# A change to a kernel

A Trainium2 kernel in Tile for eight cores. Each change is traced through the code before it is run; then its result is given, and at the end why.

## The inputs

From the reference program:

~~~python
kernel_name = 'mk_seq_preln_d1_jaxref_r4_85e362'
_drawn_inputs = setup_float32
def setup_float32(seed: int=0):
    np.random.seed(seed)
    _w = jnp.asarray
    def _L0_attn_setup():
        import jax, jax.numpy as jnp
        import numpy as np
        B, S, D, H = (2, 512, 256, 16)
        HD = D // H
        key = jax.random.key(0)
        ks = jax.random.split(key, 5)
        return {'x': jax.random.normal(ks[0], (B, S, D), dtype=jnp.float32), 'qkv_w': jax.random.normal(ks[1], (3 * D, D), dtype=jnp.float32) * (1.0 / np.sqrt(D)), 'qkv_b': jax.random.normal(ks[2], (3 * D,), dtype=jnp.float32) * 0.02, 'proj_w': jax.random.normal(ks[3], (D, D), dtype=jnp.float32) * (1.0 / np.sqrt(D)), 'proj_b': jax.random.normal(ks[4], (D,), dtype=jnp.float32) * 0.02}
    _L0_attn_in = _L0_attn_setup()
    def _L0_ffn_setup():
        import jax, jax.numpy as jnp
        import numpy as np
        FP8_MAX = 448.0
        key = jax.random.key(0)
        k_x, k_w, k_b = jax.random.split(key, 3)
        B, S, IN, OUT = (4, 2048, 256, 256)
        x = jax.random.normal(k_x, (B, S, IN), dtype=jnp.float32)
        w_fp32 = jax.random.normal(k_w, (OUT, IN), dtype=jnp.float32)
        weight_fp8 = w_fp32.astype(jnp.float8_e4m3fn).astype(jnp.float32)
        bias = jax.random.normal(k_b, (OUT,), dtype=jnp.float32)
        input_scale = jnp.ones((1,), dtype=jnp.float32)
        weight_scale = jnp.ones((1,), dtype=jnp.float32)
        return {'x': x, 'weight_fp8': weight_fp8, 'bias': bias, 'input_scale': input_scale, 'weight_scale': weight_scale}
    _L0_ffn_in = _L0_ffn_setup()
    _d = {'L0_attn_x': _L0_attn_in['x'], 'L0_attn_qkv_w': _L0_attn_in['qkv_w'], 'L0_attn_qkv_b': _L0_attn_in['qkv_b'], 'L0_attn_proj_w': _L0_attn_in['proj_w'], 'L0_attn_proj_b': _L0_attn_in['proj_b'], 'L0_ffn_weight_fp8': _L0_ffn_in['weight_fp8'], 'L0_ffn_bias': _L0_ffn_in['bias'], 'L0_ffn_input_scale': _L0_ffn_in['input_scale'], 'L0_ffn_weight_scale': _L0_ffn_in['weight_scale']}
    _x0 = _d['L0_attn_x']
    _d['L0_attn_x'] = jax.random.normal(jax.random.fold_in(jax.random.key(0), 1), (16, 512, 256), dtype=_x0.dtype)
    del _x0
    return _d
def setup_float32(seed=0):
    import zlib
    import numpy as np
    out = dict(_drawn_inputs(seed))
    spreads = {}
    factors = {}
    for name, (base, spread) in spreads.items():
        noise = np.random.default_rng([zlib.crc32(name.encode()), seed]).standard_normal(out[name].shape)
        drawn = base * np.exp(spread * noise) if base else spread * noise
        out[name] = jnp.asarray(drawn.astype(out[name].dtype))
    for name, factor in factors.items():
        out[name] = (out[name] * factor).astype(out[name].dtype)
    return out
def setup_inputs():
    return {k: jnp.asarray(v).astype(jnp.bfloat16) for k, v in setup_float32(0).items()}
~~~

## The kernel

This version passes the check below.

~~~python
from contextlib import ExitStack
import numpy as np
import concourse.bass as bass
from concourse import mybir
from concourse.masks import make_identity
F32 = mybir.dt.float32
I32 = mybir.dt.int32
BF16 = mybir.dt.bfloat16
ALU = mybir.AluOpType
ACTF = mybir.ActivationFunctionType
P = 128
S = 512
D = 256
H = 16
NB = 2
NT = S // P
GROUPS = [list(range(8))]
CHUNKS = [(0, 0, 2), (0, 2, 2), (1, 0, 2), (1, 2, 1), (1, 3, 1)]
def input_shard_spec():
    return {"L0_attn_x": (("core_a", "core_b", "hbm"), None, None)}
def kernel(tc, ins, outs):
    nc = tc.nc
    eng = mybir.EngineType
    with ExitStack() as es:
        const = es.enter_context(tc.sbuf_pool(name="const", bufs=1))
        every = [const.tile([P, 8, nq * D], BF16, name=f"every{c}") for c, (_, _, nq) in enumerate(CHUNKS)]
        cc = es.enter_context(
            tc.collective(replica_groups=GROUPS, shared_outs=[e[:] for e in every], sems=len(CHUNKS))
        )
        es.enter_context(tc.manual_schedule(engines={eng.PE, eng.Activation, eng.DVE, eng.Pool}))
        body(tc, nc, es, const, ins, outs[0], every, cc)
def body(tc, nc, es, const, ins, out, every, cc):
    work = es.enter_context(tc.sbuf_pool(name="work", bufs=2))
    small = es.enter_context(tc.sbuf_pool(name="small", bufs=4))
    ptp = es.enter_context(tc.sbuf_pool(name="ptp", bufs=6))
    psS = es.enter_context(tc.psum_pool(name="psS", bufs=3))
    psO = es.enter_context(tc.psum_pool(name="psO", bufs=1))
    psM = es.enter_context(tc.psum_pool(name="psM", bufs=1))
    x_d = ins["L0_attn_x"]
    bt = const.tile([P, P], BF16, name="bt")
    nc.vector.memset(bt[:], 0.0)
    x_sb = [const.tile([P, NT, D], BF16, name=f"x{b}") for b in range(NB)]
    wqkv = const.tile([P, 6, D], BF16, name="wqkv")
    wp = const.tile([P, 2, D], BF16, name="wp")
    wf = const.tile([P, 2, D], BF16, name="wf")
    w_d = ins["L0_attn_qkv_w"].rearrange("(c p) d -> p c d", p=P)
    xr = [x_d[b].rearrange("(p t) d -> p t d", p=P) for b in range(NB)]
    qb = ins["L0_attn_qkv_b"]
    nc.sync.dma_start(out=x_sb[0][:, 0:2, :], in_=xr[0][:, 0:2, :])
    nc.scalar.dma_start(out=wqkv[:, 0:4:2, :], in_=w_d[:, 0:4:2, :])
    nc.scalar.dma_start(out=wqkv[:, 1:4:2, :], in_=w_d[:, 1:4:2, :])
    nc.sync.dma_start(out=x_sb[0][:, 2:4, :], in_=xr[0][:, 2:4, :])
    nc.scalar.dma_start(out=wqkv[:, 4:6, :], in_=w_d[:, 4:6, :])
    for par in range(2):
        nc.sync.dma_start(
            out=bt[par:4:2, :].rearrange("G (i e) -> G i e", i=4)[:, :, 16 * par : 16 * par + 16],
            in_=qb[0:D].rearrange("(G i q e) -> q G i e", G=2, i=4, q=2)[par],
        )
    nc.sync.dma_start(out=bt[32:36, :], in_=qb[D : 3 * D].rearrange("(k p) -> k p", p=P))
    nc.sync.dma_start(out=wp[:], in_=ins["L0_attn_proj_w"].rearrange("(c p) d -> p c d", p=P))
    nc.sync.dma_start(out=wf[:], in_=ins["L0_ffn_weight_fp8"].rearrange("(c p) d -> p c d", p=P))
    pb_row = const.tile([1, 2, D], BF16, name="pb_row")
    nc.sync.dma_start(out=pb_row[:, 0, :], in_=ins["L0_attn_proj_b"].rearrange("(o d) -> o d", o=1))
    nc.sync.dma_start(out=pb_row[:, 1, :], in_=ins["L0_ffn_bias"].rearrange("(o d) -> o d", o=1))
    sc_in = const.tile([P, 2], BF16, name="sc_in")
    for i, n in enumerate(("L0_ffn_input_scale", "L0_ffn_weight_scale")):
        nc.sync.dma_start(out=sc_in[:, i : i + 1], in_=ins[n].rearrange("(o d) -> o d", o=1).to_broadcast([P, 1]))
    nc.sync.dma_start(out=x_sb[1][:], in_=xr[1])
    ident = const.tile([P, P], BF16, name="ident")
    make_identity(nc, ident[:])
    nhalf = const.tile([P, 8], F32, name="nhalf")
    nc.gpsimd.memset(nhalf[:], -0.5)
    zeros = const.tile([P, 272], BF16, name="zeros")
    nc.gpsimd.memset(zeros[:], 0.0)
    ones = const.tile([P, P], BF16, name="ones")
    nc.gpsimd.memset(ones[:], 1.0)
    wqT = const.tile([P, 2, 4, 4, 32], BF16, name="wqT")
    nc.vector.memset(wqT[:], 0.0)
    vaug = [const.tile([P, NT, H, 17], BF16, name=f"vaug{b}") for b in range(NB)]
    for b in range(NB):
        nc.vector.memset(vaug[b][:].rearrange("p t h i -> p (t h) i")[:, :, 16], 1.0)
    wkT = const.tile([P, 2, D], BF16, name="wkT")
    wvT = const.tile([P, 2, D], BF16, name="wvT")
    wpT = const.tile([P, 2, D], BF16, name="wpT")
    wfT = const.tile([P, 2, D], BF16, name="wfT")
    qT = [const.tile([P, 4, S], BF16, name=f"qT{b}") for b in range(NB)]
    kT = [const.tile([P, 2, S], BF16, name=f"kT{b}") for b in range(NB)]
    xn = [const.tile([P, NT, D], BF16, name=f"xn{b}") for b in range(NB)]
    xnT = [const.tile([P, 2, S], BF16, name=f"xnT{b}") for b in range(NB)]
    xb = [const.tile([P, NT, D], F32, name=f"xb{b}") for b in range(NB)]
    A = [const.tile([P, NT, D], BF16, name=f"A{b}") for b in range(NB)]
    R = const.tile([P, NB, 4, NT, 4], F32, name="R")
    bqk = const.tile([P, 36], F32, name="bqk")
    bv = const.tile([P, 2], BF16, name="bv")
    bias_bc = const.tile([P, 2, D], F32, name="bias_bc")
    cs = const.tile([P, 1], F32, name="cs")
    rin = const.tile([P, 1], F32, name="rin")
    def ps(pool, tag, shape, dt=F32):
        return pool.tile(shape, dt, name=tag, tag=tag)
    def norm_stats(srcs, mv):
        sts = [small.tile([P, 6], F32, name="st") for _ in srcs]
        for st, s in zip(sts, srcs):
            nc.vector.bn_stats(out=st[:], in_=s)
        for i, st in enumerate(sts):
            nc.vector.bn_aggr(out=mv[:, i, :], in_=st[:])
    def rstd(mv, rs, n):
        ve = small.tile([P, n], F32, name="ve")
        nc.vector.tensor_scalar_add(ve[:], mv[:, :, 1], 1e-5)
        nc.gpsimd.tensor_tensor(out=rs, in0=ve[:], in1=nhalf[:, :n], op=ALU.pow)
    mv0 = [const.tile([P, 2, 2], F32, name=f"mv0_{i}") for i in range(4)]
    rs0 = [const.tile([P, 2], F32, name=f"rs0_{i}") for i in range(4)]
    def ln_stats(b, hf):
        i = 2 * b + hf
        norm_stats([x_sb[b][:, 2 * hf + u, :] for u in range(2)], mv0[i])
        rstd(mv0[i], rs0[i][:], 2)
    def ln_norm(b, hf):
        i = 2 * b + hf
        for u in range(2):
            nc.vector.tensor_scalar(
                out=xn[b][:, 2 * hf + u, :], in0=x_sb[b][:, 2 * hf + u, :], scalar1=mv0[i][:, u, 0:1],
                scalar2=rs0[i][:, u : u + 1], op0=ALU.subtract, op1=ALU.mult,
            )
    def ln_norm_pool(b, hf):
        i = 2 * b + hf
        nm = const.tile([P, 2], F32, name=f"nm{i}")
        nc.gpsimd.tensor_tensor(out=nm[:], in0=mv0[i][:, :, 0], in1=rs0[i][:], op=ALU.mult)
        nc.gpsimd.tensor_scalar(out=nm[:], in0=nm[:], scalar1=-1.0, scalar2=0.0, op0=ALU.mult, op1=ALU.add)
        for u in range(2):
            nc.gpsimd.tensor_scalar(
                out=xn[b][:, 2 * hf + u, :], in0=x_sb[b][:, 2 * hf + u, :], scalar1=rs0[i][:, u : u + 1],
                scalar2=nm[:, u : u + 1], op0=ALU.mult, op1=ALU.add,
            )
    def ln_T(b, ts, pool, tag):
        pt = ps(pool, tag, [P, 2, len(ts) * P], BF16)
        for u, t in enumerate(ts):
            for k in range(2):
                nc.tensor.transpose(pt[:, k, u * P : (u + 1) * P], xn[b][:, t, k * P : (k + 1) * P], ident[:])
        nc.vector.tensor_copy(xnT[b][:, :, ts[0] * P : (ts[-1] + 1) * P], pt[:])
    def proj_mm(dst, b, w, c0, n):
        kind, g = w
        for k in range(2):
            lhsT = wqT[:, k, g].rearrange("p i e -> p (i e)") if kind == "q" else wkT[:, k, g * P : (g + 1) * P]
            nc.tensor.matmul(
                dst, lhsT=lhsT, rhs=xnT[b][:, k, c0 : c0 + n], start=(k == 0), stop=(k == 1), skip_group_check=True
            )
    def proj_dst(b, w, c0, n):
        kind, g = w
        return (qT if kind == "q" else kT)[b][:, g, c0 : c0 + n], (bqk[:, g : g + 1] if kind == "q" else bqk[:, 32 + g : 33 + g])
    def qk(b, items):
        pq = ps(psM, "m", [P, S])
        o = 0
        for w, c0, n in items:
            proj_mm(pq[:, o : o + n], b, w, c0, n)
            o += n
        o = 0
        for w, c0, n in items:
            dst, bias = proj_dst(b, w, c0, n)
            nc.vector.tensor_scalar_add(dst, pq[:, o : o + n], bias)
            o += n
    def vproj(b, hf, pool=psM, tag="m"):
        pv = ps(pool, tag, [P, 2, D])
        for u in range(2):
            for k in range(2):
                t = 2 * hf + u
                nc.tensor.matmul(
                    pv[:, u, :], lhsT=xnT[b][:, k, t * P : (t + 1) * P], rhs=wvT[:, k, :], start=(k == 0),
                    stop=(k == 1), skip_group_check=True,
                )
        nc.vector.tensor_copy(
            vaug[b][:, 2 * hf : 2 * hf + 2, :, 0:16], pv[:].rearrange("p t (h i) -> p t h i", i=16)
        )
    def w_T(pt, w, cs_):
        for k in range(2):
            for i, c in enumerate(cs_):
                nc.tensor.transpose(pt[:, k, i, :], w[:, c, k * P : (k + 1) * P], ident[:])
    def wpf_T():
        pt = ps(psM, "m", [P, 2, 2, 2, P], BF16)
        w_T(pt[:, 0], wp, (0, 1))
        w_T(pt[:, 1], wf, (0, 1))
        for i, wT in enumerate((wpT, wfT)):
            nc.vector.tensor_copy(wT[:].rearrange("p k e -> p (k e)"), pt[:, i].rearrange("p k c e -> p (k c e)"))
    rows = const.tile([1, 2, D], BF16, name="rows")
    rhi = const.tile([1, D], F32, name="rhi")
    def bias_rows():
        pv = ps(psM, "m", [1, D])
        for k in range(2):
            nc.tensor.matmul(pv[:], lhsT=bv[:, k : k + 1], rhs=wpT[:, k, :], start=(k == 0), stop=(k == 1))
        nc.vector.tensor_add(rhi[:], pv[:], pb_row[:, 0, :])
        nc.vector.tensor_copy(rows[:, 0, :], rhi[:])
        nc.vector.tensor_sub(rows[:, 1, :], rhi[:], rows[:, 0, :])
        sin32 = const.tile([P, 1], F32, name="sin32")
        nc.vector.tensor_copy(sin32[:], sc_in[:, 0:1])
        nc.vector.tensor_mul(cs[:], sc_in[:, 0:1], sc_in[:, 1:2])
        nc.vector.reciprocal(rin[:], sin32[:])
    def bias_all():
        pb = ps(psM, "m", [P, 2, D])
        for i, (lo, hi) in enumerate(((rows[:, 0, :], rows[:, 1, :]), (pb_row[:, 1, :], None))):
            nc.tensor.matmul(pb[:, i, :], lhsT=ones[0:1, :], rhs=lo, start=True, stop=hi is None, skip_group_check=True)
            if hi is not None:
                nc.tensor.matmul(pb[:, i, :], lhsT=ones[0:1, :], rhs=hi, start=False, stop=True, skip_group_check=True)
        nc.vector.tensor_copy(bias_bc[:], pb[:])
        for b in range(NB):
            nc.gpsimd.tensor_tensor(
                out=xb[b][:], in0=x_sb[b][:], in1=bias_bc[:, 0:1, :].to_broadcast([P, NT, D]), op=ALU.add
            )
    rounds = []
    for c, (b, q0, nq) in enumerate(CHUNKS):
        kn = 4 // nq
        for g in range(4):
            for k0 in range(0, NT, kn):
                rounds.append((c, b, q0, nq, g, list(range(k0, k0 + kn))))
    NR = len(rounds)
    s_tiles, p_tiles = {}, {}
    o_tile = [None]
    def scores(r):
        c, b, q0, nq, g, kts = rounds[r]
        ts = [ps(psS, "s", [P, 2, len(kts), nq * P]) for _ in range(2)]
        s_tiles[r] = ts
        for ki, kt in enumerate(kts):
            for j in range(4):
                nc.tensor.matmul(
                    ts[j // 2][:, j % 2, ki, :], lhsT=kT[b][32 * j : 32 * j + 32, g // 2, kt * P : (kt + 1) * P],
                    rhs=qT[b][32 * j : 32 * j + 32, g, q0 * P : (q0 + nq) * P], start=True, stop=True,
                    skip_group_check=True,
                )
    def exps(r):
        p_tiles[r] = []
        for t in s_tiles.pop(r):
            pT = ptp.tile(list(t.shape), BF16, name="pT", tag="pT")
            nc.scalar.activation(pT[:], t[:], ACTF.Exp, scale=0.25)
            p_tiles[r].append(pT)
    def pv(r):
        c, b, q0, nq, g, kts = rounds[r]
        if kts[0] == 0:
            o = ps(psO, "o", [P, nq, 4, 17])
            o_tile[0] = o
            nc.tensor.matmul(
                o[:].rearrange("p a b c -> p (a b c)"), lhsT=zeros[:, 0:P], rhs=zeros[:, 0 : nq * 68], start=True,
                stop=False, skip_group_check=True,
            )
        o = o_tile[0]
        pts = p_tiles.pop(r)
        for j in range(4):
            for ki, kt in enumerate(kts):
                for q in range(nq):
                    nc.tensor.matmul(
                        o[:, q, j, :], lhsT=pts[j // 2][:, j % 2, ki, q * P : (q + 1) * P],
                        rhs=vaug[b][:, kt, 8 * (g // 2) + 2 * j + g % 2, :], start=False, stop=(kt == NT - 1), skip_group_check=True,
                    )
        if kts[-1] == NT - 1:
            rr = R[:, b, g, q0 : q0 + nq, :]
            nc.vector.reciprocal(rr, o[:, :, :, 16])
            nc.vector.tensor_tensor(
                out=A[b][:, q0 : q0 + nq, P * (g // 2) : P * (g // 2) + P].rearrange("p t (j s i) -> p t j s i", s=2, i=16)[
                    :, :, :, g % 2, :
                ],
                in0=o[:, :, :, 0:16], in1=rr.unsqueeze(3).to_broadcast([P, nq, 4, 16]), op=ALU.mult,
            )
    def post(c):
        b, q0, nq = CHUNKS[c]
        n = nq * P
        aT = work.tile([P, 2, n], BF16, name=f"aT{nq}")
        x1 = work.tile([P, nq, D], F32, name=f"x1{nq}")
        x1b = work.tile([P, nq, D], F32, name=f"x1b{nq}")
        y = work.tile([P, nq, D], F32, name=f"y{nq}")
        cc_ = work.tile([P, nq, D], F32, name=f"c{nq}")
        xq = work.tile([P, nq, D], BF16, name=f"xq{nq}")
        xqT = work.tile([P, 2, n], BF16, name=f"xqT{nq}")
        res = const.tile([P, nq, D], BF16, name=f"res{c}")
        def transposes(src, t0):
            pt = ps(psM, "m", [P, 2, n], BF16)
            for u in range(nq):
                for k in range(2):
                    nc.tensor.transpose(pt[:, k, u * P : (u + 1) * P], src[:, t0 + u, k * P : (k + 1) * P], ident[:])
            return pt
        def linear(lT, wT):
            pp = ps(psM, "m", [P, nq, D])
            for u in range(nq):
                for k in range(2):
                    nc.tensor.matmul(
                        pp[:, u, :], lhsT=lT[:, k, u * P : (u + 1) * P], rhs=wT[:, k, :], start=(k == 0),
                        stop=(k == 1), skip_group_check=True,
                    )
            return pp
        def s1():
            pt = transposes(A[b], q0)
            nc.vector.tensor_copy(aT[:], pt[:])
        mv = small.tile([P, nq, 2], F32, name=f"mv{nq}")
        rs = small.tile([P, nq], F32, name=f"rs{nq}")
        rs2 = small.tile([P, nq], F32, name=f"rsb{nq}")
        def s2():
            pp = linear(aT, wpT)
            nc.vector.tensor_add(x1[:], pp[:], xb[b][:, q0 : q0 + nq, :])
            norm_stats([x1[:, u, :] for u in range(nq)], mv)
            rstd(mv, rs[:], nq)
            nc.gpsimd.tensor_tensor(
                out=x1b[:], in0=x1[:], in1=bias_bc[:, 1:2, :].to_broadcast([P, nq, D]), op=ALU.add
            )
        def s3():
            nc.vector.tensor_scalar_mul(rs2[:], rs[:], rin[:])
            for u in range(nq):
                nc.vector.tensor_scalar(
                    out=y[:, u, :], in0=x1[:, u, :], scalar1=mv[:, u, 0:1], scalar2=rs2[:, u : u + 1],
                    op0=ALU.subtract, op1=ALU.mult,
                )
            nc.vector.tensor_scalar(
                out=cc_[:].bitcast(I32), in0=y[:].bitcast(I32), scalar1=0x7F800000, scalar2=0x00400000,
                op0=ALU.bitwise_and, op1=ALU.bitwise_or,
            )
            nc.vector.tensor_scalar(
                out=cc_[:], in0=cc_[:], scalar1=1.5 * 2.0**-6, scalar2=2.0**20, op0=ALU.max, op1=ALU.mult
            )
        def s4():
            e = nc.vector if c == len(CHUNKS) - 1 else nc.gpsimd
            e.tensor_tensor(out=y[:], in0=y[:], in1=cc_[:], op=ALU.add)
            e.tensor_tensor(out=xq[:], in0=y[:], in1=cc_[:], op=ALU.subtract)
        def s5():
            pt = transposes(xq, 0)
            nc.vector.tensor_scalar(out=xqT[:], in0=pt[:], scalar1=448.0, scalar2=-448.0, op0=ALU.min, op1=ALU.max)
        def s6():
            pp = linear(xqT, wfT)
            nc.vector.scalar_tensor_tensor(
                out=res[:], in0=pp[:], scalar=cs[:], in1=x1b[:], op0=ALU.mult, op1=ALU.add
            )
            inc = cc.remote_dma_broadcast_einops(
                every[c][:], res[:].rearrange("p t d -> p (t d)"), remote_sem=cc.sems[c], repeat="R p f -> S p R f"
            )
            cc.wait_inc(cc.sems[c], inc, acquire=[every[c][:]])
            dst = out.rearrange("(r b) (p t) d -> b p r t d", b=NB, p=P)[b][:, :, q0 : q0 + nq, :]
            nc.sync.dma_start(out=dst.rearrange("p r t d -> p r (t d)"), in_=every[c][:])
        return [s1, s2, s3, s4, s5, s6]
    for G in range(2):
        pt = ps(psS, "s", [P, 2, 2, P], BF16)
        w_T(pt, wqkv, (G, 2 + G))
        for par in range(2):
            nc.scalar.copy(
                wqT[:, :, 2 * G + par, :, 16 * par : 16 * par + 16],
                pt[:, :, 0, :].rearrange("p k (i s e) -> p k i s e", i=4, s=2)[:, :, :, par, :],
            )
        nc.scalar.copy(wkT[:, :, G * P : (G + 1) * P], pt[:, :, 1, :])
    ln_stats(0, 0)
    ln_norm(0, 0)
    ln_stats(0, 1)
    ln_T(0, (0, 1), psM, "m")
    pbt = ps(psO, "o", [P, 36], BF16)
    nc.tensor.transpose(pbt[:], bt[0:36, :], ident[0:36, 0:36])
    nc.scalar.copy(bqk[:], pbt[:])
    nc.scalar.copy(bv[:], pbt[:, 34:36])
    pq = ps(psS, "s", [P, 2, S])
    proj_mm(pq[:, 0, 0:D], 0, ("q", 0), 0, D)
    proj_mm(pq[:, 1, 0:D], 0, ("k", 0), 0, D)
    dst, bias = proj_dst(0, ("k", 0), 0, D)
    nc.scalar.activation(dst, pq[:, 1, 0:D], ACTF.Identity, bias=bias)
    dst, bias = proj_dst(0, ("q", 0), 0, D)
    nc.vector.tensor_scalar_add(dst, pq[:, 0, 0:D], bias)
    ln_norm(0, 1)
    pt = ps(psS, "s", [P, 2, 2, P], BF16)
    w_T(pt, wqkv, (4, 5))
    nc.scalar.copy(wvT[:].rearrange("p k e -> p (k e)"), pt[:].rearrange("p k c e -> p (k c e)"))
    scores(0)
    ln_T(0, (2, 3), psM, "m")
    def f(fn, *args):
        return lambda: fn(*args)
    q, k = (lambda g: ("q", g)), (lambda g: ("k", g))
    fill = {r: [] for r in range(NR + 40)}
    def later(r, fn, *args):
        fill[r].append(lambda: fn(*args))
    pre = {0: [f(qk, 0, [(k(0), D, D), (q(1), 0, D)])]}
    later(0, vproj, 0, 0, psO, "o")
    later(1, qk, 0, [(k(1), 0, S)])
    later(2, vproj, 0, 1)
    later(2, qk, 0, [(q(2), 0, D), (q(3), 0, D)])
    later(4, qk, 0, [(q(0), D, D), (q(1), D, D)])
    later(5, qk, 0, [(q(2), D, D), (q(3), D, D)])
    later(6, wpf_T)
    later(7, bias_rows)
    later(8, bias_all)
    later(4, ln_stats, 1, 0)
    later(5, ln_norm_pool, 1, 0)
    later(6, ln_stats, 1, 1)
    later(7, ln_norm_pool, 1, 1)
    later(11, ln_T, 1, (0, 1, 2, 3), psM, "m")
    later(12, qk, 1, [(k(0), 0, S)])
    later(14, qk, 1, [(q(0), 0, D), (q(1), 0, D)])
    later(15, vproj, 1, 0)
    later(16, vproj, 1, 1)
    later(17, qk, 1, [(k(1), 0, S)])
    later(18, qk, 1, [(q(2), 0, D), (q(3), 0, D)])
    later(19, qk, 1, [(q(0), D, D), (q(1), D, D)])
    later(20, qk, 1, [(q(2), D, D), (q(3), D, D)])
    at = [(9, 10, 11, 12, 13, 14), (17, 18, 19, 20, 21, 22), (25, 26, 27, 28, 29, 30), (29, 30, 31, 32, 33, 34)]
    for c in range(len(CHUNKS) - 1):
        for r, fn in zip(at[c], post(c)):
            fill[r].insert(0, fn)
    for r in range(NR):
        exps(r)
        for fn in pre.get(r, []):
            fn()
        if r + 1 < NR:
            scores(r + 1)
        fs = fill.pop(r)
        for fn in fs[:1]:
            fn()
        if r > 0:
            pv(r - 1)
        for fn in fs[1:]:
            fn()
    pv(NR - 1)
    rest = [fn for r in sorted(fill) for fn in fill[r]]
    for fn in rest + post(len(CHUNKS) - 1):
        fn()
~~~

## The check

Each version is built for the chip and then run in the instruction-level simulator with its race detector on. The run must end, and the outputs must be finite and agree with the reference within bounds. A version can fail by a data race, a semaphore race, a deadlock, NaN or inf, wrong values, a read of memory that it has not written, or a refusal by the build. The simulator fills memory that was never written with NaN and refuses most reads of bytes that still belong to an earlier tile. Tile gives a tile its slot at its first write; tiles of one tag take their slots in the order in which the code first writes them, while other ready work may be reordered; a deadlock over slots is found when the kernel is built.

## Change 1, to the kernel above

~~~diff
--- before.py
+++ after.py
@@ -38,7 +38,7 @@
     psM = es.enter_context(tc.psum_pool(name="psM", bufs=1))
     x_d = ins["L0_attn_x"]
     bt = const.tile([P, P], BF16, name="bt")
-    nc.vector.memset(bt[:], 0.0)
+    nc.gpsimd.memset(bt[:], 0.0)
     x_sb = [const.tile([P, NT, D], BF16, name=f"x{b}") for b in range(NB)]
     wqkv = const.tile([P, 6, D], BF16, name="wqkv")
     wp = const.tile([P, 2, D], BF16, name="wp")
@@ -75,10 +75,11 @@
     ones = const.tile([P, P], BF16, name="ones")
     nc.gpsimd.memset(ones[:], 1.0)
     wqT = const.tile([P, 2, 4, 4, 32], BF16, name="wqT")
+    nc.gpsimd.memset(wqT[:, 0, 0, 0, 0:2], 0.0)
     nc.vector.memset(wqT[:], 0.0)
-    vaug = [const.tile([P, NT, H, 17], BF16, name=f"vaug{b}") for b in range(NB)]
+    vaug = [const.tile([P, NT, H, 32], BF16, name=f"vaug{b}") for b in range(NB)]
     for b in range(NB):
-        nc.vector.memset(vaug[b][:].rearrange("p t h i -> p (t h) i")[:, :, 16], 1.0)
+        nc.vector.memset(vaug[b][:, :, :, 16:32], 1.0)
     wkT = const.tile([P, 2, D], BF16, name="wkT")
     wvT = const.tile([P, 2, D], BF16, name="wvT")
     wpT = const.tile([P, 2, D], BF16, name="wpT")
@@ -104,9 +105,8 @@
         for i, st in enumerate(sts):
             nc.vector.bn_aggr(out=mv[:, i, :], in_=st[:])
     def rstd(mv, rs, n):
-        ve = small.tile([P, n], F32, name="ve")
-        nc.vector.tensor_scalar_add(ve[:], mv[:, :, 1], 1e-5)
-        nc.gpsimd.tensor_tensor(out=rs, in0=ve[:], in1=nhalf[:, :n], op=ALU.pow)
+        nc.gpsimd.tensor_scalar(out=rs, in0=mv[:, :, 1], scalar1=1.0, scalar2=1e-5, op0=ALU.mult, op1=ALU.add)
+        nc.gpsimd.tensor_tensor(out=rs, in0=rs, in1=nhalf[:, :n], op=ALU.pow)
     mv0 = [const.tile([P, 2, 2], F32, name=f"mv0_{i}") for i in range(4)]
     rs0 = [const.tile([P, 2], F32, name=f"rs0_{i}") for i in range(4)]
     def ln_stats(b, hf):
@@ -152,6 +152,13 @@
         for w, c0, n in items:
             proj_mm(pq[:, o : o + n], b, w, c0, n)
             o += n
+        (k0, g0), c0, n = items[0]
+        if len(items) == 2 and items[1][0] == (k0, g0 + 1) and k0 == "q":
+            nc.vector.tensor_tensor(
+                out=qT[b][:, g0 : g0 + 2, c0 : c0 + n], in0=pq[:].rearrange("p (g n) -> p g n", g=2),
+                in1=bqk[:, g0 : g0 + 2].unsqueeze(2).to_broadcast([P, 2, n]), op=ALU.add,
+            )
+            return
         o = 0
         for w, c0, n in items:
             dst, bias = proj_dst(b, w, c0, n)
@@ -232,10 +239,10 @@
     def pv(r):
         c, b, q0, nq, g, kts = rounds[r]
         if kts[0] == 0:
-            o = ps(psO, "o", [P, nq, 4, 17])
+            o = ps(psO, "o", [P, nq, 4, 32])
             o_tile[0] = o
             nc.tensor.matmul(
-                o[:].rearrange("p a b c -> p (a b c)"), lhsT=zeros[:, 0:P], rhs=zeros[:, 0 : nq * 68], start=True,
+                o[:].rearrange("p a b c -> p (a b c)"), lhsT=zeros[:, 0:P], rhs=zeros[:, 0 : nq * P], start=True,
                 stop=False, skip_group_check=True,
             )
         o = o_tile[0]
@@ -291,13 +298,14 @@
         def s2():
             pp = linear(aT, wpT)
             nc.vector.tensor_add(x1[:], pp[:], xb[b][:, q0 : q0 + nq, :])
+        def s2b():
             norm_stats([x1[:, u, :] for u in range(nq)], mv)
             rstd(mv, rs[:], nq)
+            nc.gpsimd.tensor_tensor(out=rs2[:], in0=rs[:], in1=rin[:].to_broadcast([P, nq]), op=ALU.mult)
             nc.gpsimd.tensor_tensor(
                 out=x1b[:], in0=x1[:], in1=bias_bc[:, 1:2, :].to_broadcast([P, nq, D]), op=ALU.add
             )
         def s3():
-            nc.vector.tensor_scalar_mul(rs2[:], rs[:], rin[:])
             for u in range(nq):
                 nc.vector.tensor_scalar(
                     out=y[:, u, :], in0=x1[:, u, :], scalar1=mv[:, u, 0:1], scalar2=rs2[:, u : u + 1],
@@ -328,7 +336,7 @@
             cc.wait_inc(cc.sems[c], inc, acquire=[every[c][:]])
             dst = out.rearrange("(r b) (p t) d -> b p r t d", b=NB, p=P)[b][:, :, q0 : q0 + nq, :]
             nc.sync.dma_start(out=dst.rearrange("p r t d -> p r (t d)"), in_=every[c][:])
-        return [s1, s2, s3, s4, s5, s6]
+        return [s1, s2, s2b, s3, s4, s5, s6]
     for G in range(2):
         pt = ps(psS, "s", [P, 2, 2, P], BF16)
         w_T(pt, wqkv, (G, 2 + G))
@@ -339,73 +347,74 @@
             )
         nc.scalar.copy(wkT[:, :, G * P : (G + 1) * P], pt[:, :, 1, :])
     ln_stats(0, 0)
+    ln_stats(0, 1)
     ln_norm(0, 0)
-    ln_stats(0, 1)
-    ln_T(0, (0, 1), psM, "m")
+    pt = ps(psS, "s", [P, 2, 2, P], BF16)
+    w_T(pt, wqkv, (4, 5))
+    nc.scalar.copy(wvT[:].rearrange("p k e -> p (k e)"), pt[:].rearrange("p k c e -> p (k c e)"))
     pbt = ps(psO, "o", [P, 36], BF16)
     nc.tensor.transpose(pbt[:], bt[0:36, :], ident[0:36, 0:36])
     nc.scalar.copy(bqk[:], pbt[:])
     nc.scalar.copy(bv[:], pbt[:, 34:36])
-    pq = ps(psS, "s", [P, 2, S])
-    proj_mm(pq[:, 0, 0:D], 0, ("q", 0), 0, D)
-    proj_mm(pq[:, 1, 0:D], 0, ("k", 0), 0, D)
+    ln_T(0, (0, 1), psM, "m")
+    pk = ps(psS, "s", [P, S])
+    pq = ps(psS, "s", [P, S])
+    proj_mm(pk[:, 0:D], 0, ("k", 0), 0, D)
+    proj_mm(pq[:, 0:D], 0, ("q", 0), 0, D)
     dst, bias = proj_dst(0, ("k", 0), 0, D)
-    nc.scalar.activation(dst, pq[:, 1, 0:D], ACTF.Identity, bias=bias)
+    nc.scalar.activation(dst, pk[:, 0:D], ACTF.Identity, bias=bias)
     dst, bias = proj_dst(0, ("q", 0), 0, D)
-    nc.vector.tensor_scalar_add(dst, pq[:, 0, 0:D], bias)
+    nc.vector.tensor_scalar_add(dst, pq[:, 0:D], bias)
     ln_norm(0, 1)
-    pt = ps(psS, "s", [P, 2, 2, P], BF16)
-    w_T(pt, wqkv, (4, 5))
-    nc.scalar.copy(wvT[:].rearrange("p k e -> p (k e)"), pt[:].rearrange("p k c e -> p (k c e)"))
+    ln_T(0, (2, 3), psM, "m")
     scores(0)
-    ln_T(0, (2, 3), psM, "m")
     def f(fn, *args):
         return lambda: fn(*args)
     q, k = (lambda g: ("q", g)), (lambda g: ("k", g))
     fill = {r: [] for r in range(NR + 40)}
-    def later(r, fn, *args):
-        fill[r].append(lambda: fn(*args))
+    tail = {r: [] for r in range(NR + 40)}
     pre = {0: [f(qk, 0, [(k(0), D, D), (q(1), 0, D)])]}
-    later(0, vproj, 0, 0, psO, "o")
-    later(1, qk, 0, [(k(1), 0, S)])
-    later(2, vproj, 0, 1)
-    later(2, qk, 0, [(q(2), 0, D), (q(3), 0, D)])
-    later(4, qk, 0, [(q(0), D, D), (q(1), D, D)])
-    later(5, qk, 0, [(q(2), D, D), (q(3), D, D)])
-    later(6, wpf_T)
-    later(7, bias_rows)
-    later(8, bias_all)
-    later(4, ln_stats, 1, 0)
-    later(5, ln_norm_pool, 1, 0)
-    later(6, ln_stats, 1, 1)
-    later(7, ln_norm_pool, 1, 1)
-    later(11, ln_T, 1, (0, 1, 2, 3), psM, "m")
-    later(12, qk, 1, [(k(0), 0, S)])
-    later(14, qk, 1, [(q(0), 0, D), (q(1), 0, D)])
-    later(15, vproj, 1, 0)
-    later(16, vproj, 1, 1)
-    later(17, qk, 1, [(k(1), 0, S)])
-    later(18, qk, 1, [(q(2), 0, D), (q(3), 0, D)])
-    later(19, qk, 1, [(q(0), D, D), (q(1), D, D)])
-    later(20, qk, 1, [(q(2), D, D), (q(3), D, D)])
-    at = [(9, 10, 11, 12, 13, 14), (17, 18, 19, 20, 21, 22), (25, 26, 27, 28, 29, 30), (29, 30, 31, 32, 33, 34)]
+    fill[0] += [f(vproj, 0, 0, psO, "o")]
+    fill[1] += [f(qk, 0, [(k(1), 0, S)])]
+    fill[2] += [f(vproj, 0, 1)]
+    tail[2] += [f(qk, 0, [(q(2), 0, D), (q(3), 0, D)])]
+    fill[4] += [f(qk, 0, [(q(0), D, D), (q(1), D, D)])]
+    fill[5] += [f(qk, 0, [(q(2), D, D), (q(3), D, D)])]
+    fill[6] += [wpf_T]
+    fill[7] += [bias_rows]
+    fill[8] += [bias_all]
+    tail[3] += [f(ln_stats, 1, 0)]
+    tail[4] += [f(ln_norm_pool, 1, 0)]
+    tail[5] += [f(ln_stats, 1, 1)]
+    tail[6] += [f(ln_norm_pool, 1, 1)]
+    fill[11] += [f(ln_T, 1, (0, 1, 2, 3), psM, "m")]
+    fill[12] += [f(qk, 1, [(k(0), 0, S)])]
+    tail[14] += [f(qk, 1, [(q(0), 0, D), (q(1), 0, D)])]
+    fill[15] += [f(vproj, 1, 0)]
+    fill[16] += [f(vproj, 1, 1)]
+    tail[17] += [f(qk, 1, [(k(1), 0, S)])]
+    tail[18] += [f(qk, 1, [(q(2), 0, D), (q(3), 0, D)])]
+    fill[19] += [f(qk, 1, [(q(0), D, D), (q(1), D, D)])]
+    fill[20] += [f(qk, 1, [(q(2), D, D), (q(3), D, D)])]
+    at = [(9, 10, 10, 11, 12, 13, 14), (17, 18, 18, 19, 20, 21, 22), (25, 26, 26, 27, 28, 29, 30), (29, 30, 30, 30, 31, 32, 32)]
     for c in range(len(CHUNKS) - 1):
-        for r, fn in zip(at[c], post(c)):
-            fill[r].insert(0, fn)
+        for i, (r, fn) in reversed(list(enumerate(zip(at[c], post(c))))):
+            (fill if i in (0, 1, 5, 6) else tail)[r].insert(0, fn)
     for r in range(NR):
         exps(r)
         for fn in pre.get(r, []):
             fn()
         if r + 1 < NR:
             scores(r + 1)
-        fs = fill.pop(r)
-        for fn in fs[:1]:
+        for fn in fill[r]:
             fn()
         if r > 0:
             pv(r - 1)
-        for fn in fs[1:]:
+        for fn in tail[r]:
             fn()
     pv(NR - 1)
-    rest = [fn for r in sorted(fill) for fn in fill[r]]
-    for fn in rest + post(len(CHUNKS) - 1):
+    for r in range(NR, NR + 8):
+        for fn in fill[r] + tail[r]:
+            fn()
+    for fn in post(len(CHUNKS) - 1):
         fn()
~~~

### Trace

1. The diff, in order.
 - `bt` memset moves from DVE to Pool.
 - A Pool memset of `wqT[:, 0, 0, 0, 0:2]` is added ahead of the full DVE memset.
 - `vaug` rows go from 17 to 32 columns, with columns 16:32 set to 1.0.
 - `rstd` drops the `ve` tag and runs both steps on Pool, in place in `rs`.
 - `qk` merges two bias adds into one `tensor_tensor` for neighbouring q groups.
 - `o` in `psO` becomes `[P, nq, 4, 32]`, and its zeroing matmul is `nq * P` wide.
 - `s2` is split into `s2` and `s2b`; `rs2` moves to Pool.
 - The prologue is reordered, and tag "s" gets `pk` and `pq` apart.
 - `later` is replaced by `fill` and `tail`; `at` gets seven entries per chunk; the final drain is `range(NR, NR + 8)`.

2. `bt`: Pool writes zeros to 128 partitions, then `nc.sync.dma_start` fills rows 0..3 and 32..35, and the PE transpose reads `bt[0:36, :]`. Rows 4..31 hold Pool's zeros. All of this is on one tracked tile, in code order write, DMA, read. Pool writes SBUF, which is legal.

3. `wqT`: could the small Pool memset land after the DVE memset, or after the ACT copies? Both write the same value, and the overlap makes the DVE memset depend on Pool's. Pool has the identity and the constant memsets ahead of it, none waiting on DVE work that follows. No cycle arises, and the ACT copies still come after the full memset.

4. `vaug` and `o`. `vproj` writes `[..., 0:16]` and the memset writes 16:32, so all 32 columns are written before `pv` reads `vaug[b][:, kt, head, :]`. The output `o[:, q, j, :]` is 32 wide and matches. For nq = 2 the tile is 2·4·32·4 = 1024 bytes, under a 2 KiB bank. The zeroing rhs is `zeros[:, 0:256]` of a 272-column tile. It starts with `start=True` over all 256 output columns, so every later `start=False` matmul finds its bits set; the Trainium skill (PSUM) says a matmul without `first_mm` adds where the bit is set. Column 16 is still the row sum, so `o[:, :, :, 16]` and `0:16` keep their meaning. Growth of SBUF is 4·16·15·2 = 1920 bytes per tile, 3840 in all; the large tiles are `every` at 32 KiB and `work` at about 33 KiB, which leaves ample room.

5. `rstd`: Pool computes `mv*1.0 + 1e-5` into `rs`, then `pow` with `nhalf` into `rs`. Is the same-engine read safe? The Trainium skill (GPSIMD) warns of stale reads when a different core wrote the partitions. Here each partition is read by the core that wrote it, and the dependency on `rs` is tracked besides. Shapes are `[P, n]` throughout, and nothing touches PSUM. The arithmetic equals the old form. No remaining line names `ve`.

6. `qk`: does the merged branch pick only the right calls? For `[(k(0),D,D),(q(1),0,D)]`, `items[1][0]` is ("q",1) against ("k",1), so the old path runs. One-item calls fail the length test. For `[(q(0),D,D),(q(1),D,D)]`: g0 = 0, c0 = 256, n = 256; `pq` splits into two runs of 256, matching the offsets 0 and 256 of the matmuls. The output is `qT[b][:, 0:2, 256:512]`, and the bias is `bqk[:, 0:2]` broadcast over n. Both items of every q pair share c0 and n. One input is in PSUM and one in SBUF, which the single-PSUM-input rule allows.

7. Prologue, tag "s", three slots of two banks; with `psO` and `psM` that is eight banks. The writes come in the order wT G0, wT G1, the (4,5) transposes, `pk`, `pq`, then the two tiles of `scores(0)`. `pk` needs the G0 copies done, `pq` the G1 copies, and the score tiles the `wvT` copy and the k activation. ACT runs G0 copies, G1 copies, `wvT`, `bqk`, `bv`, k activation, each needing PE work already issued. On PE, `ln_T(0, (2, 3))` needs `ln_norm(0, 1)`, which follows the q add on DVE; that add needs `pq`, issued earlier on PE. The chain only runs backwards. `ln_norm(0, 0)` after both stats still reads its own `mv0[0]` and `rs0[0]`.

8. Rounds: 8+8+8+4+4 = 32. Are operands written before they are read in code order?
 - `scores(1)` in iteration 0 follows `pre[0]`, which writes k(0) columns 256:512 and q(1).
 - `scores(4)` in iteration 3 needs k(1) from `fill[1]` and q(2) from `tail[2]`.
 - `scores(8)` in iteration 7 needs the second halves from `fill[4]` and `fill[5]`.
 - `scores(16)` in iteration 15 needs k(0) of b=1 from `fill[12]` and q(0) from `tail[14]`.
 - `scores(20)` in iteration 19 needs `tail[17]` and `tail[18]`.
 - `scores(24)` in iteration 23 needs `fill[19]` and `fill[20]`.

 For V: `pv(0)` in iteration 1 follows `fill[0]`; `pv(1)` in iteration 2 reads t = 2, 3, and `fill[2]` with `vproj(0,1)` runs just before it; `pv(16)` in iteration 17 follows `fill[15]` and `fill[16]`. All are in time.

9. Post stages. The index set `(0, 1, 5, 6)` puts s1, s2, s5, s6 in `fill` and s2b, s3, s4 in `tail`. Chunk 0: s1 9, s2 fill 10, s2b tail 10, s3 11, s4 12, s5 13, s6 14. `pv(7)` runs in iteration 8, so `A[0]` is complete at 9. `rin` comes from `fill[7]` and `xb` from `fill[8]`. Chunk 3: s2b and s3 both sit in `tail[30]`, and s5 and s6 both in `fill[32]`. Does inserting at 0 swap them? The `reversed` walk inserts the later stage first, so the earlier one ends in front. `pv(27)` runs in iteration 28 and s1 at 29. `fill[32]` is drained by `range(32, 40)` before the last chunk. No stage is lost: the highest entry is 32.

10. `psM` has one slot; is it ever held across a stage? Each stage allocates, writes and evacuates inside itself, as `s2` does with `tensor_add` before `s2b`. `work` tags have two slots; chunk 2's tiles follow chunk 0's last read at round 14, and nq = 1 tags serve chunks 3 and 4 only. `ptp` has six slots, with four tiles outstanding at `pv(r-1)`.

11. `psO`: `pbt`, `vproj(0,0)`, then the `o` tiles. A new `o` waits for the previous reciprocal and multiply on DVE, issued in an earlier iteration. The DVE work between, from `fill` and `tail`, needs no PE work issued after the new zero matmul. No cycle.

12. `s2b`: Pool multiplies `rs` by `rin[:].to_broadcast([P, nq])`, SBUF and fp32, and `rs2` is read by DVE in s3, later in code. The broadcasts in s6 keep their order 14, 22, 30, 32, end, with one semaphore per chunk, as `cc.sems[c]` shows.

13. Weighing: no fault was found. The riskiest new access is the 32-column read of `vaug` into `o`; it is closed by `nc.vector.memset(vaug[b][:, :, :, 16:32], 1.0)` and by `zeros[:, 0 : nq * P]` covering the whole tile. Next is the reordered schedule, closed by the counts of steps 8 and 9. What remains is a builder check on the new Pool or merged DVE operand forms, which no printed line suggests. The forecast is a pass.

Verdict before the run: it passes the check (chance of passing: 88 in 100).

### Result

The version passed the check.

## Why change 1 passed

A near version read memory that it had not written, or went out of bounds:

~~~text
concourse.bass_interp.WorkerFailure: Worker process crashed during simulation: 2 (exit code 1), 3 (exit code 1), 4 (exit code 1), 6 (exit code 1), 7 (exit code 1), 8 (exit code 1)
Worker 2 raised RuntimeError: Attempt to read data for sbuf tensor mv1_316 (id: 103) accessed memory that's uninitialized
(The other workers' errors are in this exception's `raised`, and on stderr.)
~~~

From that version to this one:

~~~diff
--- before.py
+++ after.py
@@ -399,5 +399,5 @@
     at = [(9, 10, 10, 11, 12, 13, 14), (17, 18, 18, 19, 20, 21, 22), (25, 26, 26, 27, 28, 29, 30), (29, 30, 30, 30, 31, 32, 32)]
     for c in range(len(CHUNKS) - 1):
-        for i, (r, fn) in enumerate(zip(at[c], post(c))):
+        for i, (r, fn) in reversed(list(enumerate(zip(at[c], post(c))))):
             (fill if i in (0, 1, 5, 6) else tail)[r].insert(0, fn)
     for r in range(NR):
~~~

The place most easily broken is the stage order within one round. For chunk 3 `at` holds `(29, 30, 30, 30, 31, 32, 32)`, so `s2b` and `s3` share `tail[30]`, and `s5` and `s6` share `fill[32]`. Each goes in with `insert(0, fn)`, so whichever is inserted last runs first. `reversed(list(enumerate(...)))` inserts `s3` before `s2b` and `s6` before `s5`, leaving each list in program order. This rule comes from the code.

The near version walks forward, which leaves `s3` ahead of `s2b` in `tail[30]`. `s3` then reads `mv[:, u, 0:1]` and `rs2` before `norm_stats` and the Pool multiply write them. With `nq` = 1 the tile is named `mv1`, and chunk 3 is its first user, matching "sbuf tensor mv1_316 … uninitialized". Chunks 0 to 2 have no two stages in one list: their `s2` and `s2b` share a round but lie in `fill` and `tail`. The same forward walk also put `s6` before `s5` in `fill[32]`; the run stopped before showing that.

The kernel before the change used a forward walk too, but its `at` gave each stage of a chunk its own round.

On a chip. No chip run of this version is shown, and a pass in the simulator leaves that open.

The trace in hindsight. Step 9 decided it: it asked whether `insert(0, fn)` swaps stages sharing a round and closed that with the `reversed` walk, which is the line that separates the near version. Step 13 ranked the `vaug` width first and the schedule second.

False, without effect on the outcome: step 9, "`A[0]` is complete at 9"; only `A[0][:, 0:2, :]` is, since chunk 1 writes the rest, and chunk 0's `s1` reads just those two. Step 2, "fills rows 0..3"; each of those rows gets 4·16 = 64 of 128 columns, and the others keep Pool's zeros. Step 8, that `scores(8)` needs `fill[5]` and `scores(24)` needs `fill[20]`; both rounds are group 0 and read only q(0), from `fill[4]` and `fill[19]`, while the q(2) halves of `fill[5]` and `fill[20]` are first read by `scores(12)` and `scores(26)`.

The pass settles step 13's open doubt about builder checks on the new Pool and merged DVE operand forms.

To carry over. When a schedule table starts placing two stages of one chunk in the same round's list, check the direction of insertion: with `insert(0, …)` the stages must be walked in reverse, or the later stage reads tiles the earlier one has not written.
